# A change to a kernel

A Trainium2 kernel in raw Bass. Each change is traced through the code before it is run; then its result is given, and at the end why.

## The inputs

From the reference program:

~~~python
kernel_name = 'mk_flamingo_gated_d2_seqx_r8_8bfa4c'
~~~

The reference program's inputs, by name, type and shape:

~~~text
x: float32 [4, 256, 256]
ctx_512: float32 [4, 256, 64]
g_xattn: float32 [2]
g_ffn: float32 [2]
L0_xattn_W_k: float32 [64, 64]
L0_xattn_b_k: float32 [64]
L0_xattn_ln_gamma: float32 [256]
L0_xattn_ln_beta: float32 [256]
L0_ffn_gate_w: float32 [1024, 256]
L0_ffn_gate_b: float32 [1024]
L0_ffn_val_w: float32 [1024, 256]
L0_ffn_val_b: float32 [1024]
L0_ffn_out_w: float32 [256, 1024]
L0_ffn_out_b: float32 [256]
L1_xattn_Wq: float32 [2048, 256]
L1_xattn_w_kc_q: float32 [16, 128, 192]
L1_xattn_w_kc_kv: float32 [16, 128, 64]
L1_xattn_W_qr: float32 [16, 192, 64]
L1_xattn_W_kr: float32 [16, 64, 64]
L1_xattn_Wo: float32 [256, 2048]
L1_ffn_gating_w: float32 [256, 8]
L1_ffn_w1: float32 [8, 256, 1024]
L1_ffn_b1: float32 [8, 1024]
L1_ffn_w2: float32 [8, 1024, 256]
L1_ffn_b2: float32 [8, 256]
~~~

## The kernel

This version passes the check below. Parts that the changes do not touch are left out, as marked.

~~~python
from contextlib import ExitStack
import numpy as np
import concourse.bass as bass
from concourse import mybir
ALU = mybir.AluOpType
ACT = mybir.ActivationFunctionType
AX = mybir.AxisListType
F32 = mybir.dt.float32
F16 = mybir.dt.float16
BF16 = mybir.dt.bfloat16
U32 = mybir.dt.uint32
P = 128
B, S, D = 4, 256, 256
T = B * S
NT = T // P
TPB = S // P
KC = D // P
DC = 64
FH = 4 * D
NH, HK, DCQ = 16, 128, 192
HALF = DCQ // 2
G = 4
NG = NH // G
# ... lines 24 to 26 left out
NE, TOPK, EH = 8, 2, 1024
MH = EH // P
CAP = -(-T * TOPK * 5 // (NE * 4))
SLOTS = NE * CAP
W3 = CAP - 2 * P
RW = 2 * D + 2 * (1 + NE)
# ... lines 33 to 38 stand in the diff
    with ctx:
        def sb(name, shape, dt=F32):
            return ctx.enter_context(nc.sbuf_tensor(name, shape, dt))
        def sem(name):
            return ctx.enter_context(nc.semaphore(name))
        def carve(arena, kb):
# ... lines 45 to 55 left out
                    a = a.rearrange("p (a b c) -> p a b c", a=shape[0], b=shape[1])
                return a
# ... lines 58 to 63 stand in the diff
        identf = sb("identf", [P, P])
        ident16 = sb("ident16", [P, P], F16)
        identb = sb("identb", [P, P], BF16)
        neg16 = sb("neg16", [P, P], F16)
        onesf = sb("onesf", [P, P])
        ctx_n = sb("ctx_n", [P, NT, DC])
# ... lines 70 to 78 left out
        magic = sb("magic", [P, 1])
# ... lines 80 to 94 left out
        kvr = [kv0_f[:, i * NT * DC // 2:(i + 1) * NT * DC // 2].bitcast(F16).rearrange("p (a b) -> p a b", a=NT)
# ... lines 96 to 104 left out
        yb = w0([NT * DC])
        w0([2 * 256])
        kvdup = w0([NT * 2, DC]).rearrange("p (t j) d -> p t j d", t=NT)
# ... lines 108 to 112 left out
        mv2 = sb("mv2", [P, NT, 2])
        ve2 = sb("ve2", [P, NT])
        rstd2 = sb("rstd2", [P, NT])
# ... lines 116 to 118 left out
        w1 = carve(lw, 34)
        g_sb = w1([2, FH])
        v_sb = w1([2, FH])
# ... lines 122 to 128 stand in the diff
        t2 = w2([2, 512])
        rope = w2([QT, 512])
# ... lines 131 to 138 left out
        kcos = sb("kcos", [P, TPB, DC])
        ksin = sb("ksin", [P, TPB, DC])
# ... lines 141 to 148 stand in the diff
        otern = s1([FH // P, D], BF16)
        wraw = [r1[:, 2048 * i:2048 * (i + 1)] for i in range(3)]
        wq = zq.rearrange("p (a b) -> p a b", a=NH)
        kcq = tabs.rearrange("p (a b) -> p a b", a=NH)
        zl = r1[:, 0:4096].rearrange("p (a b) -> p a b", a=NG * 2 * 4)
        zr = r1[:, 4096:4096 + NG * 3 * P].rearrange("p (a b) -> p a b", a=NG)
# ... lines 155 to 164 stand in the diff
        svs = sb("svs", [P, NT])
        am2 = sb("am2", [P, NT])
        qs2 = sb("qs2", [P, NT])
        sos = sb("sos", [P, NT])
        s3 = carve(se, 69)
        eraw = s3([2, KC * EH])
# ... lines 171 to 223 left out
        d_x, d_c, d_k, d_w, d_gb = [sem(f"d_x{i}") for i in range(2)], sem("d_c"), sem("d_k"), [sem(f"d_w{i}") for i in range(3)], sem("d_gb")
        d_g, d_l, d_i, d_r = sem("d_g"), sem("d_l"), sem("d_i"), sem("d_r")
        d_n, d_m, d_z, d_t = sem("d_n"), [sem(f"d_m{i}") for i in range(2)], sem("d_z"), sem("d_t")
        d_e, d_b, d_zero, d_scat, d_slot = sem("d_e"), sem("d_b"), sem("d_zero"), sem("d_scat"), [sem(f"d_slot{i}") for i in range(2)]
        d_add, d_out = [sem(f"d_add{i}") for i in range(6)], sem("d_out")
        c_dve, c_pool, c_act = sem("c_dve"), sem("c_pool"), sem("c_act")
        s_init = sem("s_init")
        v_st, g_rs = [sem(f"v_st{i}") for i in range(4)], [sem(f"g_rs{i}") for i in range(4)]
        v_u0, v_u1, v_u2, v_ob, g_xb = sem("v_u0"), sem("v_u1"), sem("v_u2"), sem("v_ob"), sem("g_xb")
# ... lines 233 to 248 stand in the diff
                                                     sem("a_at"), sem("v_at"), sem("p_cx"))
        v_rsum = sem("v_rsum")
        v_norm, p_ct, a_ct, v_ct, p_out = sem("v_norm"), sem("p_ct"), sem("a_ct"), sem("v_ct"), sem("p_out")
        v_y3, g_row, p_yT3, a_yT3, p_lg = sem("v_y3"), sem("g_row"), sem("p_yT3"), sem("a_yT3"), sem("p_lg")
        v_el, a_el, v_oh, p_pos, v_idx, v_meta = sem("v_el"), sem("a_el"), sem("v_oh"), sem("p_pos"), sem("v_idx"), sem("v_meta")
# ... lines 254 to 260 stand in the diff
        KS_BANK = (6, 7, 7, 6, 7, 6, 7, 7)
        Y2_BANK = (6, 7, 6, 7)
        def unit(u):
            bk = bank[6 + u % 2]
            if u >= 3 * NG:
                return bk[:, 0:D], [n[:, u - 3 * NG, :] for n in nn]
# ... lines 267 to 287 left out
        def _(sp):
            for h in range(2):
                sp.dma_start(x_sb[:, 4 * h:4 * h + 4, :], x_v[:, 4 * h:4 * h + 4, :]).then_inc(d_x[h], 16)
            for i, name in enumerate(("gate_wT", "val_wT", "out_wT")):
                rows_in = KC if i < 2 else FH // P
                sp.dma_start(wraw[i].rearrange("p (a b) -> p a b", a=rows_in),
                             A[name].rearrange("(a p) n -> p a n", p=P)).then_inc(d_w[i], 16)
            for i in range(2):
# ... lines 296 to 303 stand in the diff
            sp.wait_ge(a_abs, 3)
            sp.dma_start(zl, A["ZL"].rearrange("a k n -> k a n")).then_inc(d_z, 16)
            sp.dma_start(zr, A["ZR"].rearrange("a k n -> k a n")).then_inc(d_z, 16)
            for i in range(SLOTS // (2 * CAP)):
                sp.dma_start(buf_d[2 * CAP * i:2 * CAP * (i + 1), :], A["empty"]).then_inc(d_zero, 16)
            sp.wait_ge(p_set, 3 * NG)
            sp.dma_start(cosq, A["cosq"]).then_inc(d_t, 16)
            sp.dma_start(sinq, A["sinq"]).then_inc(d_t, 16)
            sp.wait_ge(p_set, KB)
            sp.wait_ge(v_u1, NT)
            sp.wait_ge(p_ks, 2 * NG)
            sp.dma_start(b2b, A["b2"].partition_broadcast(P)).then_inc(d_b, 16)
            for j in range(2):
                sp.dma_start(b2c[j * W3:(j + 1) * W3], A["b2"][:, j * P:(j + 1) * P].partition_broadcast(W3)).then_inc(d_b, 16)
            def weights(e):
                if e >= 1:
                    sp.wait_ge(v_we, 4 * e)
                sp.dma_start(eraw[:, 0, :].rearrange("p (a b) -> p a b", a=KC),
                             A["w1"][e].rearrange("(a p) n -> p a n", p=P)).then_inc(d_e, 16)
                sp.dma_start(eraw[:, 1, :].rearrange("p (a b) -> p a b", a=MH),
                             A["w2"][e].rearrange("(a p) n -> p a n", p=P)).then_inc(d_e, 16)
            def dispatched(e):
                if e == 0:
                    sp.wait_ge(d_scat, 16 * NT * TOPK)
                elif e >= 2:
                    sp.wait_ge(p_bT, 2 * (e - 1))
                    sp.wait_ge(v_meta, e - 1)
                sp.dma_start(slots_u[:, e % 2, 0:2, :], buf_d[e * CAP:e * CAP + 2 * P, :].rearrange("(a p) c -> p a c", p=P))\
                    .then_inc(d_slot[e % 2], 16)
                sp.dma_start(slots_u[0:W3, e % 2, 2, :], buf_d[e * CAP + 2 * P:(e + 1) * CAP, :]).then_inc(d_slot[e % 2], 16)
# ... lines 334 to 337 left out
            for b in range(B):
                sp.wait_ge(v_u2, b + 1)
# ... lines 340 to 342 left out
                sp.dma_start(out_v[:, pair_of(b), :], x_sb[:, pair_of(b), :]).then_inc(d_out, 16)
# ... lines 344 to 347 left out
            sp.wait_ge(d_out, 16 * B)
            for r in range(6):
                sp.wait_ge(d_add[r], 16 * NE // 2)
        @block.gpsimd
        def _(pool):
            chain = [0]
            def link(ins):
                chain[0] += 1
                ins.then_inc(c_pool, 1)
                pool.wait_ge(c_pool, chain[0])
            nc.gpsimd.memset(onesf[:, :], 1.0).then_inc(s_init, 1)
            nc.gpsimd.memset(onesb[:, :], 1.0).then_inc(s_init, 1)
            nc.gpsimd.memset(mhalf[:, :], -0.5).then_inc(s_init, 1)
            nc.gpsimd.memset(magic[:, :], MAGIC).then_inc(s_init, 1)
            pool.wait_ge(s_init, 4)
            def inv_std(a, b, stat, src, ve, dst, eps):
                link(nc.gpsimd.tensor_scalar(ve[:, a:b], src[:, a:b, 1], eps, None, ALU.add))
                nc.gpsimd.tensor_tensor(dst[:, a:b], ve[:, a:b], mhalf[:, a:b], ALU.pow).then_inc(stat, 1)
            def std(k, b):
                pool.wait_ge(v_st[k], b + 1)
                inv_std(TPB * b, TPB * b + TPB, g_rs[k], mv, vareps, rstd, 1e-5)
            def scale_std(b):
# ... lines 370 to 376 stand in the diff
                link(nc.gpsimd.tensor_tensor(zz, zz, gab.unsqueeze(1).broadcast_to([P, TPB, D]), ALU.mult))
                nc.gpsimd.tensor_tensor(zz, zz, beb.unsqueeze(1).broadcast_to([P, TPB, D]), ALU.add)\
                    .then_inc(g_z, 1)
            def add_out_bias(b):
                pool.wait_ge(v_ob, 1)
# ... lines 382 to 387 stand in the diff
                scale_std(s)
                if s >= 1:
# ... lines 390 to 412 stand in the diff
                pool.wait_ge(v_t1, c + 1)
                if c >= QT:
                    pool.wait_ge(p_qz, c // QT)
                nc.gpsimd.tensor_tensor(rope[:, c % QT, :], t1[:, c % 2, :], t2[:, c % 2, :], ALU.add)\
# ... lines 417 to 432 left out
            pool.wait_ge(v_hq, NT)
            pool.wait_ge(p_hT, NT)
# ... lines 435 to 475 left out
        def _(act):
            A_ = nc.scalar.activation
# ... lines 478 to 485 left out
            act.dma_start(beb, A["ln_beta"].partition_broadcast(P)).then_inc(d_l, 16)
            act.dma_start(ctx_n[:, :, :], A["ctx"].rearrange("(t p) d -> p t d", p=P)).then_inc(d_r, 16)
            act.dma_start(kcos[:, :, :], A["kcos"]).then_inc(d_r, 16)
            act.dma_start(ksin[:, :, :], A["ksin"]).then_inc(d_r, 16)
            act.dma_start(ident16[:, :], A["ident16"]).then_inc(d_r, 16)
            act.dma_start(identb[:, :], A["identb"]).then_inc(d_r, 16)
            act.dma_start(b1s[:, :], A["b1T"]).then_inc(d_c, 16)
            act.dma_start(gwt[:, :, :], A["gating_w"].rearrange("(a p) n -> p a n", p=P)).then_inc(d_c, 16)
            act.dma_start(trib[:, :], A["trib"]).then_inc(d_c, 16)
            act.dma_start(iota8[:, :], A["iota8"]).then_inc(d_c, 16)
            act.dma_start(spare[:, :], A["spare"]).then_inc(d_c, 16)
            act.dma_start(tokid[:, :], A["tokid"]).then_inc(d_c, 16)
            act.dma_start(side[:, :], A["side"]).then_inc(d_c, 16)
            act.wait_ge(s_init, 4)
            act.wait_ge(d_g, 32)
            A_(tgx[:, :], gx[:, :], ACT.Tanh).then_inc(s_tanh, 1)
            A_(tgf[:, :], gf[:, :], ACT.Tanh).then_inc(s_tanh, 1)
# ... lines 503 to 511 left out
            def out_turned(b):
                act.wait_ge(p_oT, b + 1)
                if b >= 2:
                    act.wait_ge(p_sim, b - 1)
                A_(outT[0:DC, b % 2, :], bank[2][0:DC, 0:S], ACT.Copy, scale=1 / 16.0).then_inc(a_oT, 1)
            def weight_mean(i):
# ... lines 518 to 523 stand in the diff
                    A_(y_sb[:, t, :], y_sb[:, t, :], ACT.Exp, bias=nm0[:, t:t + 1], accum_out=sum0[:, t:t + 1])\
                        .then_inc(a_exp0, 1)
            def unit_high(u):
                act.wait_ge(p_set, u + 1)
                src, dst = unit(u)
                A_(dst[0], src, ACT.Copy, scale=WS).then_inc(a_hi, 1)
            def unit_low(u):
                act.wait_ge(p_lo, u + 1)
                src, dst = unit(u)
                A_(dst[1], src, ACT.Copy, scale=WS).then_inc(a_lo, 1)
            for s in range(B + 1):
                if s < B:
# ... lines 536 to 566 stand in the diff
                    .then_inc(a_yT2, 1)
# ... lines 568 to 581 stand in the diff
                for u in units_at(s)[1:]:
                    unit_high(u)
                    unit_low(u - 1)
# ... lines 585 to 595 stand in the diff
                if s in (6, 7, 9):
                    yth_of({6: 0, 7: 1, 9: 2}[s])
            key_side(2 * NG - 1)
            def qz_high(g):
# ... lines 600 to 602 left out
                A_(qz[0][:, g % 2, :].rearrange("p (a b) -> p a b", a=2), qz_ps, ACT.Copy).then_inc(a_qz, 1)
            def exps(n):
# ... lines 605 to 610 left out
                for st in range(TPB):
                    A_(e_sb[:, n % 2, st * S:(st + 1) * S], bank[3 + n % 2][:, st * S:(st + 1) * S], ACT.Exp,
                       bias=nmax[:, n % 2, st:st + 1], accum_out=esum[:, g % 2, st, TURN[h]:TURN[h] + 1]).then_inc(a_exp, 1)
            def at_high(n):
# ... lines 615 to 617 left out
                A_(at[0][:, n % 2, :], bank[5][:, :], ACT.Copy).then_inc(a_at, 1)
            def ct_high(g):
# ... lines 620 to 622 left out
                A_(ct[0], bank[2][:, :], ACT.Copy).then_inc(a_ct, 1)
# ... lines 624 to 679 left out
        def _(dve):
            V = nc.vector
            chain = [0]
            def link(ins):
                chain[0] += 1
                ins.then_inc(c_dve, 1)
                dve.wait_ge(c_dve, chain[0])
            def normed(t, sig):
                V.tensor_scalar(y_sb[:, t, :], x_sb[:, t, :], mv[:, t, 0:1], rstd[:, t:t + 1],
                                ALU.subtract, ALU.mult).then_inc(sig, 1)
# ... lines 690 to 708 left out
            V.tensor_tensor(kv0, bank[2][:, :].rearrange("p (a b) -> p a b", a=NT),
                            bkb.unsqueeze(1).broadcast_to([P, NT, DC]), ALU.add).then_inc(v_kv, 1)
            xr = ctx_n[:, :, :].rearrange("p (b i) d -> p b i d", b=B)
            def context_sines():
                dve.wait_ge(d_r, 80)
# ... lines 714 to 718 left out
                link(ins)
            def context_rotated():
# ... lines 721 to 740 stand in the diff
                for i in range(TPB):
                    ins = V.bn_stats(stats2[:, TPB * b + i, :], sm[:, i, :])
                link(ins)
# ... lines 744 to 757 stand in the diff
                V.tensor_reduce(nm0[:, ts], y_sb[:, ts, :], AX.X, ALU.max, negate=True).then_inc(v_nm0, 1)
            def sim_update(b):
                dve.wait_ge(a_exp0, TPB * (b + 1))
                if b == 0:
                    dve.wait_ge(s_tanh, 2)
                ts = slice(TPB * b, TPB * b + TPB)
                link(V.reciprocal(r0[:, ts], sum0[:, ts]))
                link(V.tensor_scalar(r0[:, ts], r0[:, ts], tgx[:, 0:1], None, ALU.mult))
                for t in (TPB * b, TPB * b + 1):
                    V.scalar_tensor_tensor(x_sb[:, t, :], y_sb[:, t, :], r0[:, t:t + 1], x_sb[:, t, :],
                                           ALU.mult, ALU.add).then_inc(v_u0, 1)
# ... lines 769 to 771 left out
            def q_rows(b):
                ts = slice(TPB * b, TPB * b + TPB)
                dve.wait_ge(g_rs[1], b + 1)
                for t in (TPB * b, TPB * b + 1):
                    ins = V.tensor_scalar(y_sb[:, t, :], x_sb[:, t, :], mv[:, t, 0:1], rstd[:, t:t + 1],
                                          ALU.subtract, ALU.mult)
                link(ins)
                link(V.tensor_reduce(am[:, ts], y_sb[:, ts, :], AX.X, ALU.max, apply_absolute_value=True))
                link(V.tensor_scalar(am[:, ts], am[:, ts], 1e-5, 1 / 127.0, ALU.max, ALU.mult))
                link(V.reciprocal(qs[:, ts], am[:, ts]))
                V.tensor_scalar(sgs[:, ts], am[:, ts], gw[:, 0:1], None, ALU.mult)
                V.tensor_scalar(svs[:, ts], am[:, ts], gw[:, 1:2], None, ALU.mult)
                for t in (TPB * b, TPB * b + 1):
                    ins = V.tensor_scalar(y_sb[:, t, :], y_sb[:, t, :], qs[:, t:t + 1], MAGIC, ALU.mult, ALU.add)
                link(ins)
                for t in (TPB * b, TPB * b + 1):
# ... lines 788 to 794 stand in the diff
                                    kvt[0][:, 512 * i:512 * i + 512], ALU.subtract).then_inc(v_krl, 1)
# ... lines 796 to 851 stand in the diff
            def ffn_out(t):
                dve.wait_ge(p_fo, t + 1)
                dve.wait_ge(g_xb, t // TPB + 1)
                V.scalar_tensor_tensor(x_sb[:, t, :], bank[5][:, 0:D], sos[:, t:t + 1], x_sb[:, t, :], ALU.mult, ALU.add)\
                    .then_inc(v_u1, 1)
            def ytl_of(b):
                dve.wait_ge(a_yT2, b + 1)
                V.tensor_tensor(ytl[:, :, b * S:(b + 1) * S], bank[Y2_BANK[b]].rearrange("p (a b) -> p a b", a=KC),
                                yth[:, :, b * S:(b + 1) * S], ALU.subtract).then_inc(v_yT2, 1)
            def turn(c):
# ... lines 862 to 870 left out
                V.tensor_tensor(o[:, 1, :], r[:, 0, :], sn[:, 1, :], ALU.mult).then_inc(v_t2, 1)
# ... lines 872 to 897 stand in the diff
                    stats_of((s - 3) // 2, v_st[2])
# ... lines 899 to 902 left out
            def qz_low(g):
                dve.wait_ge(a_qz, g + 1)
                hi, lo = [q[:, g % 2, :].rearrange("p (a b) -> p a b", a=2) for q in qz]
                V.tensor_tensor(lo, qz_ps, hi, ALU.subtract).then_inc(v_qz, 1)
            def maxima(n):
# ... lines 908 to 910 left out
                V.tensor_reduce(nmax[:, n % 2, :], bank[3 + n % 2][:, :].rearrange("p (a b) -> p a b", a=TPB),
                                AX.X, ALU.max, negate=True).then_inc(v_max, 1)
            def at_low(n):
                dve.wait_ge(a_at, n + 1)
                V.tensor_tensor(at[1][:, n % 2, :], bank[5][:, :], at[0][:, n % 2, :], ALU.subtract).then_inc(v_at, 1)
# ... lines 916 to 919 left out
            def norm(g):
# ... lines 921 to 925 left out
                V.tensor_tensor(cxn.rearrange("p (a b) -> p a b", b=DC),
                                bank[6][:, :].rearrange("p (a b) -> p a b", b=DC),
                                rs.unsqueeze(2).broadcast_to([P, TPB * G, DC]), ALU.mult).then_inc(v_norm, 1)
# ... lines 929 to 1065 left out
            for e in range(NE):
# ... lines 1067 to 1078 left out
                for i in range(3):
                    k = 3 * e + i
                    d, bias = (D, b2b) if i < 2 else (P, b2c)
# ... lines 1082 to 1089 left out
        def _(pe):
            M = nc.tensor.matmul
            TR = nc.tensor.transpose
# ... lines 1093 to 1128 left out
            def unit_product(u):
# ... lines 1130 to 1141 left out
                elif u % 3 < KC:
                    kc = u % 3
# ... lines 1144 to 1149 left out
                else:
                    for kc in range(KC):
                        for hh in range(G):
                            h, at32 = u // 3 * G + hh, 32 * (0, 2, 1, 3)[hh]
                            ins = M(bk.rearrange("p (a b c) -> p a b c", a=KC, b=2)[:, kc, :, at32:at32 + 32],
                                    wq[:, h, kc * P:(kc + 1) * P],
                                    kcq[:, h, :].rearrange("p (a b) -> p a b", a=2)[:, :, DC:HALF],
                                    start=(kc == 0 and hh == 0), stop=False, skip_group_check=True)
                ins.then_inc(p_set, 1)
            def unit_rest(u):
                if u == 0:
                    pe.wait_ge(a_neg, 1)
                pe.wait_ge(a_hi, u + 1)
# ... lines 1163 to 1173 stand in the diff
                ins.then_inc(p_kr, 1)
            for s in range(B + 1):
                if s < B:
                    turn_rows0(s)
# ... lines 1178 to 1192 stand in the diff
                if u < 2:
                    pe.wait_ge(a_lo, KB - 1 + u)
# ... lines 1195 to 1199 left out
                for j in range(2):
                    M(bk[:, j * DC:(j + 1) * DC], zl[:, 4 * u + j, :], zr[:, g, j * DC:(j + 1) * DC],
                      start=True, stop=True)
                for j in range(2):
                    ins = M(bk[:, P:2 * P], zl[:, 4 * u + 2 + j, :], zr[:, g, (1 + j) * P:(2 + j) * P],
                            start=(j == 0), stop=(j == 1))
# ... lines 1206 to 1229 stand in the diff
                    pe.wait_ge(v_u1, t)
                for j in range(FH // P):
                    ins = TR(bank[5][:, :].bitcast(BF16)[:, j * P:(j + 1) * P], hq[:, t % 2, j * P:(j + 1) * P],
                             identb[:, :])
                ins.then_inc(p_hT, 1)
            def ffn_product(t):
                pe.wait_ge(a_hT, t + 1)
                if t == 0:
                    pe.wait_ge(v_tern, 3)
# ... lines 1239 to 1241 left out
                ins.then_inc(p_fo, 1)
# ... lines 1243 to 1250 left out
            def queries(c):
                g, t = c // QT, c % QT
                b, col = g // NG, (g % NG) * G * HALF + t * P
                if c == 0:
# ... lines 1255 to 1261 stand in the diff
                    pe.wait_ge(v_qz, g)
                if t == 0 and c >= 1:
# ... lines 1264 to 1266 left out
                for half in range(2):
                    n = 0
                    for a, w in PASSES:
                        for kc in range(KC):
                            ins = M(tile_bank(c)[:, half * S:(half + 1) * S], m1[w][:, kc, half, col:col + P],
                                    (yth, ytl)[a][:, kc, b * S:(b + 1) * S], start=(n == 0), stop=(n == 5))
                            n += 1
# ... lines 1274 to 1287 stand in the diff
                if s >= 2:
                    turn_h(s - 2)
# ... lines 1290 to 1330 left out
            def scores(p):
# ... lines 1332 to 1337 left out
                for st in range(TPB):
                    col = pair * S + st * P
# ... lines 1340 to 1381 left out
            def project(g):
# ... lines 1383 to 1386 left out
                for pair in range(2):
                    for a, w in PASSES:
                        for st in range(TPB):
                            first = g % NG == 0 and pair == 0 and (a, w) == (0, 0)
# ... lines 1391 to 1515 left out
def tables():
# ... lines 1517 to 1519 left out
        return np.repeat(np.sin(f), 2, axis=-1), np.repeat(np.cos(f), 2, axis=-1)
# ... lines 1521 to 1526 left out
    ks, kc = rot(S, DC)
# ... lines 1528 to 1532 left out
    return {
# ... lines 1534 to 1537 left out
        "iota8": np.tile(np.arange(NE, dtype=np.float32), (P, 1)),
    }
def kernel(**inputs):
# ... lines 1541 to 1545 left out
    for g in range(NG):
        for hh in range(G):
            h = G * g + hh
            tile, side = hh // 2, hh % 2
            for half in range(2):
                wqr = a["L1_xattn_W_qr"][h, half * HALF:(half + 1) * HALF, :]
                zl[g, half, tile, side, :, side * DC:(side + 1) * DC] = wqr[:DC].T
                zl[g, half, 2 + side, tile, :, side * DC + tile * 32:side * DC + tile * 32 + 32] = wqr[DC:].T
            zr[g, side, :, 0, tile, :] = a["L1_xattn_W_kr"][h].T
            zr[g, tile, :, 1 + side, tile, :] = a["L1_xattn_W_kr"][h].T
    arrays = {
        "x": a["x"], "ctx": a["ctx_512"].reshape(T, DC), "ctxT": a["ctx_512"].reshape(T, DC).T,
# ... lines 1558 to 1565 stand in the diff
        "b1T": a["L1_ffn_b1"].reshape(NE * MH, P).T, "b2": a["L1_ffn_b2"],
        **tables(),
# ... lines 1568 to 1578 left out
~~~

## The check

Each version is built for the chip and then run in the instruction-level simulator with its race detector on. The run must end, and the outputs must be finite and agree with the reference within bounds. A version can fail by a data race, a semaphore race, a deadlock, NaN or inf, wrong values, a read of memory that it has not written, or a refusal by the build. The simulator fills memory that was never written with NaN and refuses most reads of bytes that still belong to an earlier tile.

## Change 1, to the kernel above

~~~diff
--- before.py
+++ after.py
@@ -33,6 +33,7 @@
 WS = 64.0
 MAGIC = 12582912.0
 PASSES = ((0, 0), (0, 1), (1, 0))
+NPART = 6
 TURN = (0, 2, 1, 3)
 def program(nc, A, out):
     ctx = ExitStack()
@@ -58,6 +59,7 @@
             return take
         psum = ctx.enter_context(nc.psum_tensor("psum", [P, 8 * 512], F32))
         bank = [psum[:, 512 * i:512 * i + 512] for i in range(8)]
+        gate_ps, val_ps = psum[:, 512:3 * 512], psum[:, 3 * 512:5 * 512]
         qz_ps = psum[:, 512:3 * 512].rearrange("p (a b) -> p a b", a=2)[:, :, 0:S]
         x_sb = sb("x_sb", [P, NT, D])
         y_sb = sb("y_sb", [P, NT, D])
@@ -122,7 +124,7 @@
         hq = w1([2, FH], BF16)
         hqT = w1([2, FH], BF16)
         q_sb = w1([NT, D], BF16)
-        qT = w1([2, D], BF16)
+        qT = w1([2, D + P], BF16)
         w2 = carve(lw, 34)
         w2([4 * 256])
         t1 = w2([2, 512])
@@ -141,8 +143,7 @@
         s1 = carve(se, 69)
         r1 = s1([28 * 256])
         r2 = s1([20 * 256])
-        gb_b = s1([FH])
-        vb_b = s1([FH])
+        bias6 = s1([2 * FH], BF16)
         ob_b = s1([D])
         gtern = s1([KC, FH], BF16)
         vtern = s1([KC, FH], BF16)
@@ -155,10 +156,15 @@
         woT = r2[:, 0:4096].rearrange("p (a b) -> p a b", a=NH)
         kckv = r2[:, 4096:5120].rearrange("p (a b) -> p a b", a=NH)
         wabs = sb("wabs", [P, 3])
+        igw = sb("igw", [P, 3])
+        nb2 = sb("nb2", [P, NT])
+        bcol = sb("bcol", [P, 2 * FH // P])
+        brest = sb("brest", [P, 2 * FH // P])
+        bpart = sb("bpart", [P, 2 * FH // P, NPART], BF16)
+        rrest = sb("rrest", [P, NT])
+        rpart = sb("rpart", [P, NT, NPART], BF16)
         gw = sb("gw", [P, 3])
         gwo = sb("gwo", [P, 1])
-        thr = sb("thr", [P, 3])
-        nthr = sb("nthr", [P, 3])
         am = sb("am", [P, NT])
         qs = sb("qs", [P, NT])
         sgs = sb("sgs", [P, NT])
@@ -233,16 +239,19 @@
         s_tanh = sem("s_tanh")
         p_kvT, a_kvT, p_kv, v_kv = sem("p_kvT"), sem("a_kvT"), sem("p_kv"), sem("v_kv")
         v_y0, p_yT0, a_yT0, p_oT, a_oT = sem("v_y0"), sem("p_yT0"), sem("a_yT0"), sem("p_oT"), sem("a_oT")
-        p_sim, v_sst, g_srs, v_z, g_z, v_nm0, a_exp0 = (sem("p_sim"), sem("v_sst"), sem("g_srs"), sem("v_z"),
+        p_sim, v_sst, g_srs, a_z, g_z, v_nm0, a_exp0 = (sem("p_sim"), sem("v_sst"), sem("g_srs"), sem("a_z"),
                                                        sem("g_z"), sem("v_nm0"), sem("a_exp0"))
         a_abs, p_abs, v_tern = sem("a_abs"), sem("p_abs"), sem("v_tern")
-        v_q, p_qT, a_qT, p_gv, v_gv, a_silu = sem("v_q"), sem("p_qT"), sem("a_qT"), sem("p_gv"), sem("v_gv"), sem("a_silu")
-        g_u, v_hq, p_hT, a_hT, p_fo = sem("g_u"), sem("v_hq"), sem("p_hT"), sem("a_hT"), sem("p_fo")
+        v_q, p_qT, a_qT, p_gate, p_val, v_gv, a_silu = (sem("v_q"), sem("p_qT"), sem("a_qT"), sem("p_gate"), sem("p_val"),
+                                                        sem("v_gv"), sem("a_silu"))
+        v_thr, a_rw, g_bp, p_b6, a_b6, g_rp = sem("v_thr"), sem("a_rw"), sem("g_bp"), sem("p_b6"), sem("a_b6"), sem("g_rp")
+        v_nb, v_ctx, a_dup = sem("v_nb"), sem("v_ctx"), sem("a_dup")
+        v_hq, p_hT, a_hT, p_fo = sem("v_hq"), sem("p_hT"), sem("a_hT"), sem("p_fo")
         v_qs2, a_rnd = sem("v_qs2"), sem("a_rnd")
         a_neg, p_set, a_hi, p_lo, a_lo, p_ks, a_ks = (sem("a_neg"), sem("p_set"), sem("a_hi"), sem("p_lo"), sem("a_lo"),
                                                      sem("p_ks"), sem("a_ks"))
         v_y2, p_yT2, a_yT2, v_yT2 = sem("v_y2"), sem("p_yT2"), sem("a_yT2"), sem("v_yT2")
-        v_kr, p_kr, a_kr, v_krl = sem("v_kr"), sem("p_kr"), sem("a_kr"), sem("v_krl")
+        p_kr, a_kr, v_krl = sem("p_kr"), sem("a_kr"), sem("v_krl")
         p_qb, v_t1, v_t2, g_rope = sem("p_qb"), sem("v_t1"), sem("v_t2"), sem("g_rope")
         p_qz, a_qz, v_qz = sem("p_qz"), sem("a_qz"), sem("v_qz")
         p_sc, v_max, a_exp, p_at, a_at, v_at, p_cx = (sem("p_sc"), sem("v_max"), sem("a_exp"), sem("p_at"),
@@ -254,7 +263,6 @@
         a_we, v_we = sem("a_we"), sem("v_we")
         p_bT, a_bT, v_bT = sem("p_bT"), sem("a_bT"), sem("v_bT")
         p_h, a_h, v_h, g_h, p_oe, v_oe = sem("p_h"), sem("a_h"), sem("v_h"), sem("g_h"), sem("p_oe"), sem("v_oe")
-        UD = 5 * FH // 8
         NCONST = 16 * 7
         SIM_BANK = (0, 1, 3, 4)
         KB = 3 * NG + NH // 2
@@ -296,8 +304,8 @@
                 hs16 = slice(i * NH // 2, (i + 1) * NH // 2)
                 sp.dma_start(wq[:, hs16, :], A["Wq"].rearrange("(h k) n -> k h n", k=P)[:, hs16, :]).then_inc(d_m[i], 16)
                 sp.dma_start(kcq[:, hs16, :], A["w_kc_q"].rearrange("h k n -> k h n")[:, hs16, :]).then_inc(d_m[i], 16)
-            for dst, name in ((gb_b, "gate_b"), (vb_b, "val_b"), (ob_b, "out_b")):
-                sp.dma_start(dst, A[name].partition_broadcast(P)).then_inc(d_gb, 16)
+            sp.dma_start(bcol[:, :], A["gvbT"]).then_inc(d_gb, 16)
+            sp.dma_start(ob_b, A["out_b"].partition_broadcast(P)).then_inc(d_gb, 16)
             sp.dma_start(woT, A["WoT"].rearrange("(h k) n -> k h n", k=P)).then_inc(d_n, 16)
             sp.dma_start(kckv, A["w_kc_kv"].rearrange("h k n -> k h n")).then_inc(d_n, 16)
             sp.wait_ge(v_tern, 3)
@@ -370,7 +378,7 @@
                 pool.wait_ge(v_sst, b + 1)
                 inv_std(TPB * b, TPB * b + TPB, g_srs, mv2, ve2, rstd2, 1e-6)
             def scale_shift(b):
-                pool.wait_ge(v_z, b + 1)
+                pool.wait_ge(a_z, b + 1)
                 if b == 0:
                     pool.wait_ge(d_l, 64)
                 zz = y_sb[:, TPB * b:TPB * b + TPB, :]
@@ -382,6 +390,27 @@
                 pool.wait_ge(v_q, TPB * (b + 1))
                 xs = x_sb[:, TPB * b:TPB * b + TPB, :]
                 nc.gpsimd.tensor_tensor(xs, xs, ob_b.unsqueeze(1).broadcast_to([P, TPB, D]), ALU.add).then_inc(g_xb, 1)
+            def bias_parts():
+                pool.wait_ge(v_thr, 1)
+                pool.wait_ge(d_gb, 32)
+                w = FH // P
+                for k in range(2):
+                    ins = nc.gpsimd.tensor_scalar(bcol[:, k * w:(k + 1) * w], bcol[:, k * w:(k + 1) * w], igw[:, k:k + 1], None,
+                                                  ALU.mult)
+                    link(ins)
+                link(nc.gpsimd.tensor_copy(bpart[:, :, 0], bcol[:, :]))
+                link(nc.gpsimd.tensor_tensor(brest[:, :], bcol[:, :], bpart[:, :, 0], ALU.subtract))
+                link(nc.gpsimd.tensor_copy(bpart[:, :, 1], brest[:, :]))
+                link(nc.gpsimd.tensor_tensor(bpart[:, :, 2], brest[:, :], bpart[:, :, 1], ALU.subtract))
+                link(nc.gpsimd.tensor_copy(bpart[:, :, 3:5], bpart[:, :, 0:2]))
+                nc.gpsimd.tensor_copy(bpart[:, :, 5], bpart[:, :, 0]).then_inc(g_bp, 1)
+            def row_parts(b):
+                pool.wait_ge(v_q, TPB * (b + 1))
+                ts = slice(TPB * b, TPB * b + TPB)
+                link(nc.gpsimd.tensor_copy(rpart[:, ts, 0:3], qs[:, ts].unsqueeze(2).broadcast_to([P, TPB, 3])))
+                link(nc.gpsimd.tensor_tensor(rrest[:, ts], qs[:, ts], rpart[:, ts, 0], ALU.subtract))
+                link(nc.gpsimd.tensor_copy(rpart[:, ts, 3:5], rrest[:, ts].unsqueeze(2).broadcast_to([P, TPB, 2])))
+                nc.gpsimd.tensor_tensor(rpart[:, ts, 5], rrest[:, ts], rpart[:, ts, 3], ALU.subtract).then_inc(g_rp, 1)
             for b in range(B):
                 std(0, b)
             for s in range(B):
@@ -390,23 +419,20 @@
                     scale_shift(s - 1)
             std(1, 0)
             scale_shift(B - 1)
-            for b in range(1, B):
-                std(1, b)
-                if b == 2:
-                    add_out_bias(0)
-            def gate_value(t):
-                pool.wait_ge(a_silu, t + 1)
-                pool.wait_ge(v_gv, 2 * t + 2)
-                nc.gpsimd.tensor_tensor(v_sb[:, t % 2, UD:FH], v_sb[:, t % 2, UD:FH], g_sb[:, t % 2, UD:FH], ALU.mult)\
-                    .then_inc(g_u, 1)
-            for s in range(1, NT + 1):
-                gate_value(s - 1)
-                if s == 1:
-                    add_out_bias(1)
-                if s in (2, 4):
-                    add_out_bias(1 + s // 2)
-                if s >= 4 and s % 2 == 0:
-                    std(2, (s - 4) // 2)
+            bias_parts()
+            std(1, 1)
+            row_parts(0)
+            std(1, 2)
+            row_parts(1)
+            std(1, 3)
+            add_out_bias(0)
+            row_parts(2)
+            add_out_bias(1)
+            row_parts(3)
+            add_out_bias(2)
+            add_out_bias(3)
+            for b in range(B - 1):
+                std(2, b)
             pool.wait_ge(d_t, 32)
             def rotate(c):
                 pool.wait_ge(v_t2, 2 * c + 2)
@@ -518,6 +544,17 @@
                 act.wait_ge(d_w[i], 16)
                 A_((gtern, vtern, otern)[i].rearrange("p a b -> p (a b)"), wraw[i], ACT.Abs, accum_out=wabs[:, i:i + 1])\
                     .then_inc(a_abs, 1)
+            def sim_normed(b):
+                act.wait_ge(v_nb, b + 1)
+                sm = bank[SIM_BANK[b]].rearrange("p (a b) -> p a b", a=TPB)
+                for i in range(TPB):
+                    t = TPB * b + i
+                    ins = A_(y_sb[:, t, :], sm[:, i, :], ACT.Identity, bias=nb2[:, t:t + 1], scale=rstd2[:, t:t + 1])
+                ins.then_inc(a_z, 1)
+            def weight_rounded(i):
+                act.wait_ge(v_thr, 1)
+                act.wait_ge(a_abs, i + 1)
+                A_(wraw[i], wraw[i], ACT.Identity, bias=magic[:, :], scale=igw[:, i:i + 1]).then_inc(a_rw, 1)
             def sim_exp(b):
                 act.wait_ge(v_nm0, b + 1)
                 for t in (TPB * b, TPB * b + 1):
@@ -536,31 +573,44 @@
                     rows_turned(s)
                 if s >= 1:
                     out_turned(s - 1)
+                if s >= 2:
+                    sim_normed(s - 2)
                 if s in (1, 3):
                     weight_mean(s // 2)
             weight_mean(2)
-            act.wait_ge(v_kr, 2)
-            A_(kvr[0], kvdup[:, :, 0, :], ACT.Copy).then_inc(a_kr, 1)
+            sim_normed(B - 1)
+            act.wait_ge(v_ctx, 1)
+            for j in range(2):
+                A_(kvdup[:, :, j, :], ctx_n[:, :, :], ACT.Copy).then_inc(a_dup, 1)
+            A_(kvr[0], ctx_n[:, :, :], ACT.Copy).then_inc(a_kr, 1)
             for i in range(2):
                 act.wait_ge(p_kr, i + 1)
                 A_(kvt[0][:, 512 * i:512 * i + 512], bank[2 - 2 * i][:, :], ACT.Copy).then_inc(a_kr, 1)
             act.wait_ge(d_r, 80)
             A_(neg16[:, :], ident16[:, :], ACT.Copy, scale=-1.0 / WS).then_inc(a_neg, 1)
             sim_exp(0)
+            weight_rounded(0)
             for u in range(8):
                 unit_high(u)
                 if u >= 1:
                     unit_low(u - 1)
-                if u in (1, 3, 6):
-                    sim_exp({1: 1, 3: 2, 6: 3}[u])
+                if u in (1, 3, 5):
+                    sim_exp({1: 1, 3: 2, 5: 3}[u])
+                if u in (2, 4):
+                    weight_rounded(u // 2)
+                if u == 6:
+                    act.wait_ge(p_b6, 1)
+                    for k in range(2):
+                        A_(bias6[0:NPART, k * FH:(k + 1) * FH], bank[1 + 2 * k][0:NPART, :].bitcast(BF16), ACT.Copy)\
+                            .then_inc(a_b6, 1)
             def key_side(u):
                 act.wait_ge(p_ks, u + 1)
                 A_(zp[:, u, :], bank[KS_BANK[u]][:, 0:2 * P], ACT.Copy).then_inc(a_ks, 1)
             def q_turned(t):
                 act.wait_ge(p_qT, t + 1)
                 if t >= 2:
-                    act.wait_ge(p_gv, 2 * t - 2)
-                A_(qT[:, t % 2, :], bank[0][:, 0:P].bitcast(BF16), ACT.Copy).then_inc(a_qT, 1)
+                    act.wait_ge(p_val, t - 1)
+                A_(qT[:, t % 2, :], bank[0][:, 0:P + P // 2].bitcast(BF16), ACT.Copy).then_inc(a_qT, 1)
             def yth_of(b):
                 act.wait_ge(p_yT2, b + 1)
                 A_(yth[:, :, b * S:(b + 1) * S], bank[Y2_BANK[b]].rearrange("p (a b) -> p a b", a=KC), ACT.Copy)\
@@ -568,14 +618,22 @@
             for s in range(NT + 2):
                 if s == 0:
                     q_turned(0)
-                if s + 1 < NT:
-                    q_turned(s + 1)
+                    q_turned(1)
+                if s < NT:
+                    act.wait_ge(p_gate, s + 1)
+                    if s >= 2:
+                        act.wait_ge(v_gv, s - 1)
+                    A_(g_sb[:, s % 2, :], gate_ps, ACT.Silu, scale=sgs[:, s:s + 1]).then_inc(a_silu, 1)
+                if s + 2 < NT:
+                    q_turned(s + 2)
                 for u in units_at(s)[0:1]:
                     unit_high(u)
                     unit_low(u - 1)
-                if s < NT:
-                    act.wait_ge(v_gv, 2 * s + 1)
-                    A_(g_sb[:, s % 2, :], g_sb[:, s % 2, :], ACT.Silu).then_inc(a_silu, 1)
+                if 1 <= s <= NT:
+                    t = s - 1
+                    act.wait_ge(v_qs2, t + 1)
+                    A_(v_sb[:, t % 2, :], v_sb[:, t % 2, :], ACT.Identity, bias=magic[:, :], scale=qs2[:, t:t + 1])\
+                        .then_inc(a_rnd, 1)
                 if s >= 2:
                     act.wait_ge(p_hT, s - 1)
                     A_(hqT[:, s % 2, :], bank[5][:, :].bitcast(BF16), ACT.Copy).then_inc(a_hT, 1)
@@ -585,11 +643,6 @@
                 if s == 6:
                     unit_low(KB - 1)
                     key_side(0)
-                if 1 <= s <= NT:
-                    t = s - 1
-                    act.wait_ge(v_qs2, t + 1)
-                    A_(v_sb[:, t % 2, :], v_sb[:, t % 2, :], ACT.Identity, bias=magic[:, :], scale=qs2[:, t:t + 1])\
-                        .then_inc(a_rnd, 1)
                 for u in keys_at(s):
                     if u > 0:
                         key_side(u)
@@ -721,20 +774,17 @@
                 for b in range(B):
                     ins = V.tensor_tensor(xr[:, b], xr[:, b], kcos[:, :, :], ALU.mult)
                 link(ins)
-                link(V.tensor_tensor(ctx_n[:, :, :], ctx_n[:, :, :], yb.rearrange("p (t d) -> p t d", t=NT), ALU.add))
-                for j in range(2):
-                    V.tensor_copy(kvdup[:, :, j, :], ctx_n[:, :, :]).then_inc(v_kr, 1)
+                V.tensor_tensor(ctx_n[:, :, :], ctx_n[:, :, :], yb.rearrange("p (t d) -> p t d", t=NT), ALU.add)\
+                    .then_inc(v_ctx, 1)
             def thresholds():
                 dve.wait_ge(p_abs, 1)
                 link(V.tensor_scalar(gw[:, :], bank[5][:, 0:3], 1.0 / (FH * D), 1e-5, ALU.mult, ALU.max))
-                V.tensor_scalar(thr[:, :], gw[:, :], 0.5, None, ALU.mult)
-                link(V.tensor_scalar(nthr[:, :], gw[:, :], -0.5, None, ALU.mult))
-            def below(i):
+                V.reciprocal(igw[:, :], gw[:, :]).then_inc(v_thr, 1)
+            def ternary(i):
+                dve.wait_ge(a_rw, i + 1)
                 dst = (gtern, vtern, otern)[i].rearrange("p a b -> p (a b)")
-                link(V.tensor_scalar(dst, wraw[i], nthr[:, i:i + 1], None, ALU.is_lt))
-            def above(i):
-                dst = (gtern, vtern, otern)[i].rearrange("p a b -> p (a b)")
-                V.scalar_tensor_tensor(dst, wraw[i], thr[:, i:i + 1], dst, ALU.is_gt, ALU.subtract).then_inc(v_tern, 1)
+                link(V.tensor_scalar(dst, wraw[i], MAGIC, 1.0, ALU.subtract, ALU.min))
+                V.tensor_scalar(dst, dst, -1.0, None, ALU.max).then_inc(v_tern, 1)
             def sim_stats(b):
                 dve.wait_ge(p_sim, b + 1)
                 sm = bank[SIM_BANK[b]].rearrange("p (a b) -> p a b", a=TPB)
@@ -744,14 +794,10 @@
                 for i in range(TPB):
                     ins = V.bn_aggr(mv2[:, TPB * b + i, :], stats2[:, TPB * b + i, :])
                 ins.then_inc(v_sst, 1)
-            def sim_normed(b):
+            def sim_bias(b):
                 dve.wait_ge(g_srs, b + 1)
-                sm = bank[SIM_BANK[b]].rearrange("p (a b) -> p a b", a=TPB)
-                for i in range(TPB):
-                    t = TPB * b + i
-                    ins = V.tensor_scalar(y_sb[:, t, :], sm[:, i, :], mv2[:, t, 0:1], rstd2[:, t:t + 1],
-                                          ALU.subtract, ALU.mult)
-                ins.then_inc(v_z, 1)
+                ts = slice(TPB * b, TPB * b + TPB)
+                V.scalar_tensor_tensor(nb2[:, ts], mv2[:, ts, 0], -1.0, rstd2[:, ts], ALU.mult, ALU.mult).then_inc(v_nb, 1)
             def sim_max(b):
                 dve.wait_ge(g_z, b + 1)
                 ts = slice(TPB * b, TPB * b + TPB)
@@ -788,7 +834,7 @@
                     V.tensor_scalar(q_sb[:, t, :], y_sb[:, t, :], MAGIC, 127.0, ALU.subtract, ALU.min).then_inc(v_q, 1)
             def keys_low():
                 dve.wait_ge(a_kr, 1)
-                V.tensor_tensor(kvr[1], kvdup[:, :, 0, :], kvr[0], ALU.subtract).then_inc(v_krl, 1)
+                V.tensor_tensor(kvr[1], ctx_n[:, :, :], kvr[0], ALU.subtract).then_inc(v_krl, 1)
                 for i in range(2):
                     dve.wait_ge(a_kr, i + 2)
                     V.tensor_tensor(kvt[1][:, 512 * i:512 * i + 512], bank[2 - 2 * i][:, :],
@@ -796,56 +842,50 @@
             sim_stats(0)
             context_sines()
             sim_stats(1)
-            sim_normed(0)
+            sim_bias(0)
             context_rotated()
-            sim_normed(1)
+            sim_bias(1)
             sim_stats(2)
             sim_max(0)
-            sim_normed(2)
+            sim_bias(2)
             sim_stats(3)
+            sim_bias(3)
             thresholds()
-            below(0)
             sim_max(1)
             sim_update(0)
             q_stats(0)
-            sim_normed(3)
-            above(0)
             sim_max(2)
             keys_low()
             sim_update(1)
             q_stats(1)
-            below(1)
+            ternary(0)
+            q_rows(0)
             sim_max(3)
-            q_rows(0)
-            above(1)
             sim_update(2)
             q_stats(2)
-            below(2)
+            ternary(1)
+            q_rows(1)
             sim_update(3)
             q_stats(3)
-            above(2)
-            q_rows(1)
-            dve.wait_ge(d_gb, 48)
+            ternary(2)
+            dve.wait_ge(d_gb, 32)
             V.tensor_scalar(gwo[:, :], tgf[:, 0:1], gw[:, 2:3], None, ALU.mult)
             V.tensor_scalar(ob_b, ob_b, tgf[:, 0:1], None, ALU.mult).then_inc(v_ob, 1)
-            def evict(s, dst, first, scale, bias):
-                dve.wait_ge(p_gv, 2 * s + (2 if first == 3 else 1))
-                for i in range(2):
-                    ins = V.scalar_tensor_tensor(dst[:, s % 2, 512 * i:512 * i + 512], bank[first + i][:, :], scale[:, s:s + 1],
-                                                 bias[:, 512 * i:512 * i + 512], ALU.mult, ALU.add)
-                ins.then_inc(v_gv, 1)
+            def gated(t):
+                dve.wait_ge(p_val, t + 1)
+                dve.wait_ge(a_silu, t + 1)
+                if t >= 2:
+                    dve.wait_ge(v_hq, t - 1)
+                V.scalar_tensor_tensor(v_sb[:, t % 2, :], val_ps, svs[:, t:t + 1], g_sb[:, t % 2, :], ALU.mult, ALU.mult)\
+                    .then_inc(v_gv, 1)
             def h_rows(t):
                 dve.wait_ge(a_rnd, t + 1)
                 if t >= 2:
                     dve.wait_ge(p_hT, t - 1)
                 V.tensor_scalar(hq[:, t % 2, :], v_sb[:, t % 2, :], MAGIC, 127.0, ALU.subtract, ALU.min).then_inc(v_hq, 1)
             def peak(t):
-                r = t % 2
-                dve.wait_ge(a_silu, t + 1)
-                dve.wait_ge(v_gv, 2 * t + 2)
-                link(V.tensor_tensor(v_sb[:, r, 0:UD], v_sb[:, r, 0:UD], g_sb[:, r, 0:UD], ALU.mult))
-                dve.wait_ge(g_u, t + 1)
-                link(V.tensor_reduce(am2[:, t:t + 1], v_sb[:, r, :], AX.X, ALU.max, apply_absolute_value=True))
+                dve.wait_ge(v_gv, t + 1)
+                link(V.tensor_reduce(am2[:, t:t + 1], v_sb[:, t % 2, :], AX.X, ALU.max, apply_absolute_value=True))
                 link(V.tensor_scalar(am2[:, t:t + 1], am2[:, t:t + 1], 1e-5, 1 / 127.0, ALU.max, ALU.mult))
                 V.reciprocal(qs2[:, t:t + 1], am2[:, t:t + 1]).then_inc(v_qs2, 1)
                 V.tensor_scalar(sos[:, t:t + 1], am2[:, t:t + 1], gwo[:, 0:1], None, ALU.mult)
@@ -872,26 +912,21 @@
                 V.tensor_tensor(t1[:, c % 2, :], tile_bank(c)[:, :], cosq[:, c % QT, :], ALU.mult).then_inc(v_t1, 1)
             for s in range(NT + 2):
                 if s < NT:
-                    evict(s, g_sb, 1, sgs, gb_b)
+                    gated(s)
+                    peak(s)
                 if s == NT + 1:
                     turn(0)
-                if s >= 2:
-                    h_rows(s - 2)
+                if 1 <= s <= NT:
+                    h_rows(s - 1)
                 if s in (7, 8):
                     ytl_of(s - 7)
-                if s < NT:
-                    if s >= 2:
-                        dve.wait_ge(v_hq, s - 1)
-                    evict(s, v_sb, 3, svs, vb_b)
-                if 1 <= s <= NT:
-                    peak(s - 1)
                 if s == NT + 1:
                     turn(1)
                 if s >= 2:
                     ffn_out(s - 2)
-                if s == 1:
+                if s == 0:
                     q_rows(2)
-                if s == 3:
+                if s == 2:
                     q_rows(3)
                 if s >= 3 and s % 2 == 1:
                     dve.wait_ge(v_u1, s - 1)
@@ -1163,11 +1198,11 @@
                 dst, (high, _) = unit(u)
                 M(dst, neg16[:, :], high, start=False, stop=True, skip_group_check=True).then_inc(p_lo, 1)
             def turn_keys(i):
-                pe.wait_ge(v_kr, 2)
+                pe.wait_ge(a_dup, 2)
                 if i == 0:
                     pe.wait_ge(a_oT, B)
                 else:
-                    pe.wait_ge(v_z, 1)
+                    pe.wait_ge(a_z, 1)
                 for j in range(4):
                     ins = TR(bank[2 - 2 * i][:, j * P:(j + 1) * P], kvdup[:, 4 * i + j].rearrange("p a b -> p (a b)"),
                              identf[:, :])
@@ -1178,15 +1213,25 @@
                 if s >= 1:
                     values0(s - 1)
                     sims0(s - 1)
-            turn_keys(0)
-            turn_keys(1)
             pe.wait_ge(s_init, 4)
             pe.wait_ge(a_abs, 3)
             M(bank[5][:, 0:3], onesf[:, :], wabs[:, :], start=True, stop=True).then_inc(p_abs, 1)
+            turn_keys(0)
+            turn_keys(1)
+            def bias_rows():
+                pe.wait_ge(g_bp, 1)
+                pe.wait_ge(a_z, B)
+                pe.wait_ge(d_r, 80)
+                for c in range(2 * FH // P):
+                    k, w = c // (FH // P), c % (FH // P)
+                    ins = TR(bank[1 + 2 * k][0:NPART, :].bitcast(BF16)[:, w * P:(w + 1) * P], bpart[:, c, :], identb[:, :])
+                ins.then_inc(p_b6, 1)
             for u in range(8):
                 unit_product(u)
                 if u >= 1:
                     unit_rest(u - 1)
+                if u == 6:
+                    bias_rows()
             def key_side(u):
                 if u == 0:
                     pe.wait_ge(d_z, 32)
@@ -1206,24 +1251,36 @@
                 ins.then_inc(p_ks, 1)
             def turn_q(t):
                 pe.wait_ge(v_q, t + 1)
+                pe.wait_ge(g_rp, t // TPB + 1)
                 if t >= 1:
                     pe.wait_ge(a_qT, t)
                 for kc in range(KC):
                     ins = TR(bank[0][:, 0:P].bitcast(BF16)[:, kc * P:(kc + 1) * P], q_sb[:, t, kc * P:(kc + 1) * P],
                              identb[:, :])
+                ins = TR(bank[0][0:NPART, P:P + P // 2].bitcast(BF16), rpart[:, t, :], identb[:, :])
                 ins.then_inc(p_qT, 1)
-            def gate_value(s):
+            def hidden(s, wt, first, col):
+                for i in range(2):
+                    for kc in range(KC):
+                        M(bank[first + i][:, :], qT[:, s % 2, kc * P:(kc + 1) * P], wt[:, kc, 512 * i:512 * i + 512],
+                          start=(kc == 0), stop=False)
+                    ins = M(bank[first + i][:, :], qT[0:NPART, s % 2, D:D + P],
+                            bias6[0:NPART, col + 512 * i:col + 512 * i + 512], start=False, stop=True)
+                return ins
+            def gate(s):
                 pe.wait_ge(a_qT, s + 1)
                 if s == 0:
+                    pe.wait_ge(v_tern, 1)
+                    pe.wait_ge(a_b6, 2)
+                else:
+                    pe.wait_ge(a_silu, s)
+                hidden(s, gtern, 1, 0).then_inc(p_gate, 1)
+            def value(s):
+                if s == 0:
                     pe.wait_ge(v_tern, 2)
-                for w, (wt, o) in enumerate(((gtern, 1), (vtern, 3))):
-                    if s >= 1:
-                        pe.wait_ge(v_gv, 2 * s - 1 + w)
-                    for i in range(2):
-                        for kc in range(KC):
-                            ins = M(bank[o + i][:, :], qT[:, s % 2, kc * P:(kc + 1) * P],
-                                    wt[:, kc, 512 * i:512 * i + 512], start=(kc == 0), stop=(kc == KC - 1))
-                    ins.then_inc(p_gv, 1)
+                else:
+                    pe.wait_ge(v_gv, s)
+                hidden(s, vtern, 3, FH).then_inc(p_val, 1)
             def turn_h(t):
                 pe.wait_ge(v_hq, t + 1)
                 if t >= 1:
@@ -1255,7 +1312,8 @@
                     pe.wait_ge(a_qT, NT)
                     pe.wait_ge(a_lo, KB)
                 if c == 1:
-                    pe.wait_ge(v_gv, 2 * NT)
+                    pe.wait_ge(a_silu, NT)
+                    pe.wait_ge(v_gv, NT)
                 if t == 0:
                     pe.wait_ge(v_yT2, b + 1)
                 if t == 1 and g >= 1:
@@ -1274,14 +1332,16 @@
                 ins.then_inc(p_qb, 1)
             for s in range(NT + 2):
                 if s == 0:
-                    pe.wait_ge(v_z, B)
                     pe.wait_ge(v_krl, 3)
-                    pe.wait_ge(d_r, 80)
                     turn_q(0)
+                    turn_q(1)
+                    gate(0)
                 if s < NT:
-                    gate_value(s)
+                    value(s)
                 if s + 1 < NT:
-                    turn_q(s + 1)
+                    gate(s + 1)
+                if s + 2 < NT:
+                    turn_q(s + 2)
                 for u in units_at(s)[0:1]:
                     unit_product(u)
                     unit_rest(u - 1)
@@ -1558,8 +1618,8 @@
         "g_xattn": a["g_xattn"], "g_ffn": a["g_ffn"],
         "W_kT": a["L0_xattn_W_k"].T, "b_k": a["L0_xattn_b_k"], "ln_gamma": a["L0_xattn_ln_gamma"],
         "ln_beta": a["L0_xattn_ln_beta"],
-        "gate_wT": a["L0_ffn_gate_w"].T, "gate_b": a["L0_ffn_gate_b"], "val_wT": a["L0_ffn_val_w"].T,
-        "val_b": a["L0_ffn_val_b"], "out_wT": a["L0_ffn_out_w"].T, "out_b": a["L0_ffn_out_b"],
+        "gate_wT": a["L0_ffn_gate_w"].T, "val_wT": a["L0_ffn_val_w"].T,
+        "gvbT": np.concatenate([a["L0_ffn_gate_b"], a["L0_ffn_val_b"]]).reshape(2 * FH // P, P).T, "out_wT": a["L0_ffn_out_w"].T, "out_b": a["L0_ffn_out_b"],
         "Wq": a["L1_xattn_Wq"], "w_kc_q": a["L1_xattn_w_kc_q"], "w_kc_kv": a["L1_xattn_w_kc_kv"],
         "WoT": a["L1_xattn_Wo"].T, "ZL": zl.reshape(NG * 2 * 4, P, P), "ZR": zr.reshape(NG, P, 3 * P),
         "gating_w": a["L1_ffn_gating_w"], "w1": a["L1_ffn_w1"], "w2": a["L1_ffn_w2"],
~~~

### Trace

1. Hunks in order.
 - `NPART = 6`; views `gate_ps` (banks 1-2) and `val_ps` (banks 3-4).
 - `qT` grows to `[2, D + P]` BF16; `gb_b`/`vb_b` give way to `bias6`; small tiles `igw, nb2, bcol, brest, bpart, rrest, rpart` arrive and `thr/nthr` go.
 - Semaphores: `v_z`→`a_z`, `p_gv`→`p_gate/p_val`, new `v_thr, a_rw, g_bp, p_b6, a_b6, g_rp, v_nb, v_ctx, a_dup`; `g_u`, `v_kr` and `UD` go.
 - SP: two `d_gb` loads instead of three.
 - Pool: `bias_parts`, `row_parts`, new order, `gate_value` removed.
 - ACT: `sim_normed`, `weight_rounded`, `kvdup` copies, `bias6` copies, wider `q_turned`, SiLU straight from PSUM.
 - DVE: `ternary`, `sim_bias`, `gated`, `peak`, new order.
 - PE: `bias_rows`, sixth-part transpose in `turn_q`, `hidden/gate/value`. Host: `gvbT`.

2. Does the front half deadlock? DVE `sim_max(0)` needs `g_z` 1, hence `a_z` 1, from ACT `sim_normed(0)` at s=2, which needs `v_nb` 1; `sim_bias(0)` stands earlier on DVE. `sim_bias(2)` needs `g_srs` 3; Pool reaches `scale_std(2)` after `scale_shift(0)`, which needs only `a_z` 1. `sim_bias(3)` needs `scale_std(3)`, after `scale_shift(1)` and `a_z` 2. `thresholds` needs `p_abs`, from PE after `a_abs` 3, and ACT's `weight_mean(2)` follows `sim_normed(2)`, fed by `sim_bias(2)`. `turn_keys` now follows the `p_abs` matmul, so `a_dup` 2, which follows `sim_normed(3)`, closes no cycle.

3. The units section. `weight_rounded(0)` needs `v_thr` 1. `sim_exp(1..3)` at u=1,3,5 need `v_nm0` 2..4. `ternary(0)` precedes `sim_max(3)` and needs `a_rw` 1, issued before the units. `ternary(1)` and `(2)` need rounds at u=2 and u=4. `sim_max(3)` needs `scale_shift(3)`, after `std(1, 0)`, fed by `q_stats(0)`. At u=6 ACT waits `p_b6`; PE issues `bias_rows` after `unit_rest(5)`, needing `g_bp`, which needs only `v_thr`, `d_gb` 32 and Pool's earlier work. No cycle.

4. The main loop. PE s=0: `turn_q(0)`, `turn_q(1)`, `gate(0)`, `value(0)`, `gate(1)`, `turn_q(2)`. ACT has `q_turned(0)`, `q_turned(1)`, SiLU(0), `q_turned(2)` with `p_val` 1. `turn_q(2)` needs `v_q` 3 and `g_rp` 2, from `q_rows(1)` before the loop and `row_parts(1)`. `turn_q(4)` at s=2 needs `g_rp` 3: `q_rows(2)` is at DVE s=0, and `add_out_bias(0)` ahead of `row_parts(2)` needs only `v_ob` and `v_q` 2. `turn_q(6)` at s=4 needs `q_rows(3)`, at DVE s=2 after `ffn_out(0)`, which PE's s=2 work feeds. Last trip: `value(7)` needs `v_gv` 7. All satisfiable.

5. Buffer reuse. `qT` slot 0 is rewritten for t=2 after `p_val` 1, which follows `gate(0)` and `value(0)`. `g_sb` slot 0 at s=2 waits `v_gv` 1. `v_sb` at t=2 waits `v_hq` 1. `gate(s)` waits `a_silu` s and `value(s)` waits `v_gv` s, so banks 1-2 and 3-4 are free. `queries(1)` waits both at NT. Bank 2 and bank 0 readers are covered by `v_krl` 3, which follows the ACT copies.

6. Is `bias_rows` safe in banks 1 and 3? It waits `a_z` B, and each `a_z` follows DVE statistics through `v_sst` and `v_nb`. `gate(0)` waits `a_b6` 2. Eight 128-column bf16 transposes fill 2048 bytes, one bank exactly. Closed.

7. Arithmetic. The six products are r0·(b0,b1,b2), r1·(b0,b1), r2·b0, approximating qs·bias/gw; scaling by `sgs` = am·gw returns the bias. `gvbT` column c lands at `bias6` columns 128c. `ternary` gives round(w/gw) clipped to ±1; bf16 holds the small intermediates. ACT now reads `sgs` written by DVE; later DVE instructions carrying `v_q` stand behind it, and the Trainium skill's PSUM page calls that queue strict FIFO. `gated` has one PSUM tensor input, as that page requires.

8. Arenas: `qT` adds 512 bytes per partition after 28 KiB of earlier `w1` tiles, inside 34 KiB; `s1` shrinks by 4 KiB. What else in `se` overlaps the shifted `ob_b/gtern/vtern/otern` is left out, so nothing rests on it.

9. Who writes all the bytes that `q_turned` reads? It reads `bank[0][:, 0:P + P // 2].bitcast(BF16)`: 128 partitions, bf16 columns 0..383. The two `q_sb` transposes write columns 0..255 on all partitions. The new one writes `bank[0][0:NPART, P:P + P // 2]`: columns 256..383 on partitions 0..5 only. Partitions 6..127 keep older bytes.

10. What are those bytes? The last earlier writer of bank 0 in the printed code is `turn_keys(1)`: `bank[2 - 2 * i]` with i=1, using `identf` and fp32 `kvdup`. Its j=1 block covers fp32 columns 128..255 on all partitions. So the bytes are written, and G closes. But they are fp32 values of the rotated context, now read as bf16 pairs. A high half is an ordinary bf16. A low half is sixteen mantissa bits, and is NaN or inf whenever its bits 14..7 are all ones, about 1 in 256.

11. Count: 122 partitions × 64 words = 7808 low halves, about 30 non-finite patterns. `context_rotated` forms sums of products in fp32, so low mantissa bits are effectively arbitrary. The Copy converts the values and writes NaN or inf into `qT[6:128, t % 2, 256:384]`, at t=0 already. No ordering avoids it.

12. Does it reach an output? `hidden` takes `qT[0:NPART, s % 2, D:D + P]` and `bias6[0:NPART, ...]`, so only six partitions enter the product. The dirty part is never consumed, and the final values stay correct. The fault therefore matters only if non-finite values are caught on the way. The Trainium skill does not say how that is tested.

13. Weighing. Waits, banks and arithmetic close. The one certain irregularity on every schedule is the full-partition Copy in `q_turned` over a region whose new transpose fills six partitions, with fp32 remains decoded as bf16. If intermediate values are held to finiteness, it stops at the first `q_turned`; if only outputs are, the version passes, line `qT[0:NPART, s % 2, D:D + P]` closing it. The failure on the way is forecast, with moderate confidence.

Verdict before the run: it produces NaN or inf (chance of passing: 42 in 100).

### Result

The version produced NaN or inf.

~~~text
NonfiniteError: psum has 29 nan elements, 0.059000651041666664%
~~~

## Trying a fix

Steps 9 to 11 found this: 29 NaN elements at 0.059000651% make 49152, the 128 × 384 that `q_turned` reads from `bank[0]`. A repair must keep the activation off partitions 6 to 127 there; splitting the copy matches what `hidden` consumes.

~~~diff
--- before.py
+++ after.py
@@ -611,5 +611,6 @@
                 if t >= 2:
                     act.wait_ge(p_val, t - 1)
-                A_(qT[:, t % 2, :], bank[0][:, 0:P + P // 2].bitcast(BF16), ACT.Copy).then_inc(a_qT, 1)
+                A_(qT[:, t % 2, 0:D], bank[0][:, 0:P].bitcast(BF16), ACT.Copy)
+                A_(qT[0:NPART, t % 2, D:D + P], bank[0][0:NPART, P:P + P // 2].bitcast(BF16), ACT.Copy).then_inc(a_qT, 1)
             def yth_of(b):
                 act.wait_ge(p_yT2, b + 1)
~~~

Each copy now reads only bytes that `turn_q` has just written, and `hidden` reads exactly what the two copies write. `a_qT` still rises once per row tile, on the later copy, as `sim_normed` does with `a_z`, so every wait count holds. `bias6` already copies six partitions only. The risk left is a race or wrong value later in the reordered main loop, which the early stop hid. Chance of passing: 75 in 100.

The patched version passed the check.

The run confirms that the non-finite read is gone and that no second fault follows on the simulator; the patched version was not run on a chip. It only quiets the check: `hidden` takes the same values as before. It gives up the single copy, for one more ACT instruction per row tile. "A repair must keep the activation off partitions 6 to 127" is too strong: `turn_q` could instead fill those partitions.

## Why change 1 failed

The deciding rule comes from the message: a PSUM operand is tested for NaN even where its values are unused. Before the change `q_turned` copied `bank[0][:, 0:P]`, wholly written by the two `q_sb` transposes. `hidden` takes `qT[0:NPART, s % 2, D:D + P]`, so by the code no result on a chip would change (not run there).

The trace in hindsight. Steps 9 to 11 decided it, and they hold. A false phrase, in step 2: `scale_shift(0)` "needs only `a_z` 1". With b == 0 it also waits `d_l` for 64; its deadlock finding is not changed by that. The result settles the doubt of steps 12 and 13: the checker holds intermediate data to finiteness. Step 11's arbitrary mantissa bits were an estimate. Step 8 left the `se` overlap open because lines are left out. The patched version passed, so no second fault showed.

To carry over. When an instruction reads a PSUM region on more partitions or columns than the latest writes filled, find what the rest last held and how it decodes in the dtype of the read, even if only the freshly written part is used later.
